# A change to a kernel

A Trainium2 kernel in raw Bass. Each change is traced through the code before it is run; then its result is given, and at the end why.

## The inputs

The reference program's inputs, by name, type and shape:

~~~text
x: float32 [2, 1024, 256]
ctx_1024: float32 [2, 77, 256]
mask_BxS2_bf0: bool [2, 77]
g_xattn: float32 [1]
g_ffn: float32 [1]
L0_xattn_wq: float32 [256, 256]
L0_xattn_bq: float32 [256]
L0_xattn_wk: float32 [256, 256]
L0_xattn_bk: float32 [256]
L0_xattn_wv: float32 [256, 256]
L0_xattn_bv: float32 [256]
L0_xattn_wo: float32 [256, 256]
L0_xattn_bo: float32 [256]
L0_ffn_Wr: float32 [256, 8]
L0_ffn_br: float32 [8]
L0_ffn_ln_g: float32 [256]
L0_ffn_ln_b: float32 [256]
L0_ffn_W1: float32 [8, 256, 1024]
L0_ffn_b1: float32 [8, 1024]
L0_ffn_W2: float32 [8, 1024, 256]
L0_ffn_b2: float32 [8, 256]
~~~

## The kernel

This version passes the check below. Parts that the changes do not touch are left out, as marked.

~~~python
from contextlib import ExitStack
import concourse.bass as bass
from concourse import mybir
F32 = mybir.dt.float32
F32R = mybir.dt.float32r
BF16 = mybir.dt.bfloat16
I32 = mybir.dt.int32
U8 = mybir.dt.uint8
ALU = mybir.AluOpType
ACT = mybir.ActivationFunctionType
AX = mybir.AxisListType
B, S, D = 2, 1024, 256
H, DH = 16, 16
LK = 77
E, F = 8, 1024
T = B * S
NT = T // 128
TPB = NT // B
NS = NT + E - 1
NC = 10
HK = H * LK
PW = 520
NEG = -1.0e30
EPS = 1e-5
ROUND = 1.5 * 2.0 ** 30
CONST_COLS = [
    ("ident", 128), ("bdm", 8), ("causal", LK),
    ("w8", 8), ("w8m", 8), ("k128", 24), ("tri8", 64), ("iota23", NS), ("iota128", 128),
    ("pcol", 1), ("p32", 1), ("t1", NT), ("mhalf", 1),
]
CONST_AT = {}
_at = 0
for _n, _w in CONST_COLS:
    CONST_AT[_n] = (_at, _at + _w)
    _at += _w
CONST_W = _at
def chunk_head(c):
    return min((128 * c) // LK, H - 3)
class Queues:
    def __init__(self, sems):
        self.sems = sems
        self.items = {k: [] for k in sems}
        self.count = {k: 0 for k in sems}
        self.level = 0
    def put(self, eng, fn, *waits, inc=True):
        self.items[eng].append((fn, [w for w in waits if w is not None], inc, self.level))
        if inc:
            self.count[eng] += 1
        return (self.sems[eng], self.count[eng])
    def emit(self, name, eng, goes_on=None, otherwise=None):
        passed = {}
        arms = []
        for fn, waits, inc, level in self.items[name]:
            while len(arms) < level:
                arms.append(eng.If(goes_on(len(arms) + 1)))
                arms[-1].__enter__()
            need = {}
            for sem, v in waits:
                if passed.get(id(sem), 0) < v and need.get(id(sem), (None, 0))[1] < v:
                    need[id(sem)] = (sem, v)
            for sem, v in need.values():
                eng.wait_ge(sem, v)
                passed[id(sem)] = v
            ins = fn(eng)
            if inc:
                ins.then_inc(self.sems[name], 1)
        while arms:
            n = len(arms)
            arms.pop().__exit__(None, None, None)
            if otherwise is not None:
                with eng.Else():
                    otherwise(eng, n)
def flamingo(nc, x, ctx_in, mask, g_x, g_f, wq, bq, wk, bk, wv, bv, wo, bo,
             Wr, br, ln_g, ln_b, W1, b1, W2, b2, consts, sel, out):
    scratch = nc.dram_tensor("rows_dram", [T, PW], F32, kind="Internal").ap()
    x_rows = x.rearrange("b s d -> (b s) d")
    out_rows = out.rearrange("b s d -> (b s) d")
    with ExitStack() as ctx:
        tiles_only = ExitStack()
        def sb(name, shape, dt=F32, to=ctx):
            return to.enter_context(nc.sbuf_tensor(name, shape, dt))
        def sbt(name, shape, dt=F32):
            return sb(name, shape, dt, tiles_only)
        def sem(name):
            return ctx.enter_context(nc.semaphore(name))
        W1s = sb("W1s", [128, E * 2048])
        W2s = sb("W2s", [128, E * 2048])
        cst = sb("cst", [128, CONST_W])
        bcol = sb("bcol", [128, 8])
        idxg = sb("idxg", [128, NS], I32)
        idxs = sb("idxs", [128, NS], I32)
        slot_e = sb("slot_e", [128, NS + 1], I32)
        ohe = sb("ohe", [128, NS], BF16)
        b96 = sb("b96", [96, F + D], BF16)
        pay = sbt("pay", [128, 3, PW])
        Kbd = sbt("Kbd", [128, B, 2, 8 * LK])
        xs = sbt("xs", [128, NT, D])
        wT = {n: sbt(f"{n}T", [128, 2, D]) for n in ("wq", "wo")}
        bob = sbt("bob", [128, D])
        brb = sbt("brb", [128, E])
        wrs = sbt("wrs", [128, 2, E])
        gx = sbt("gx", [128, 2])
        tg = sbt("tg", [128, 2])
        maskr = sbt("maskr", [128, B * LK], U8)
        valid = sbt("valid", [128, B, LK])
        vm = sbt("vm", [128, 18])
        pois = sbt("pois", [128, 2 * B])
        cz = sbt("cz", [128, 2 * B])
        vcol = sbt("vcol", [128, B])
        VB = sbt("VB", [128, B, NC, 51])
        bias0 = sbt("bias0", [128, B, LK], BF16)
        identb = sbt("identb", [128, 128], BF16)
        upperb = sbt("upperb", [128, 128], BF16)
        iotab = sbt("iotab", [128, 128], BF16)
# ... lines 115 to 118 left out
        XX = sbt("XX", [128, 4, 128])
        QT = sbt("QT", [128, 2, 128])
        mx = sbt("mx", [128, 2, H])
        Pb = sbt("Pb", [128, 2, NC * 128])
        PT = sbt("PT", [128, 2, NC, 128])
        rden = sbt("rden", [128, 2, H])
        On = sbt("On", [128, D])
        OT = sbt("OT", [128, 2, 128])
# ... lines 127 to 131 left out
        bst = xs[0:96, 0:5, :].rearrange("p t d -> p (t d)")
        at = {"W1": [W1s, 6 * 2048], "W2": [W2s, 6 * 2048]}
        def stage(w, n, parts=128):
            buf, lo = at[w]
            at[w][1] = lo + n
            return buf[0:parts, lo:lo + n]
        wr4 = {n: stage("W1", 512).rearrange("p (k d) -> p k d", k=2) for n in ("wk", "wq", "wv", "wo")}
        for n in ("wk", "wv"):
# ... lines 140 to 147 left out
        KT = stage("W2", 2 * B * LK).rearrange("p (m b k) -> p m b k", m=2, b=B)
        KV = stage("W2", 2 * B * LK).rearrange("p (m b k) -> p m b k", m=2, b=B)
        vnat = stage("W2", B * H * 17, LK).rearrange("p (b h w) -> p b h w", b=B, w=17)
        brow = stage("W2", 128, 8)
        KI = stage("W2", B * LK).rearrange("p (b k) -> p b k", b=B)
        upper = stage("W1", 128)
        def cv(name):
            a, b_ = CONST_AT[name]
            return cst[:, a:b_]
        ident = cv("ident")
        pS = ctx.enter_context(nc.psum_tensor("pS", [128, 4, 512], F32))
        pT = ctx.enter_context(nc.psum_tensor("pT", [128, 2, 512], F32))
        pA = ctx.enter_context(nc.psum_tensor("pA", [128, 512], F32))
        pB = ctx.enter_context(nc.psum_tensor("pB", [128, 512], F32))
        q = Queues({n: sem(f"s_{n}") for n in ("pe", "act", "dve", "pool", "sp")})
        put = q.put
        dsem = {}
        def load(eng, key, dst, src, *waits):
            s = dsem[key] = sem(f"d_{key}")
            put(eng, lambda e: e.dma_start(dst, src).then_inc(s, 16), *waits, inc=False)
            return (s, 16)
        def mm(o, l, r, *waits, start=True, stop=True, inc=True, skip=False):
            return put("pe", lambda e: e.matmul(o, l, r, start=start, stop=stop, skip_group_check=skip),
                       *waits, inc=inc)
        def tr(o, i, *waits, inc=True, idn=None):
            n = i.shape[0]
            idn = ident if idn is None else idn
            return put("pe", lambda e: e.transpose(o, i, idn[0:n, 0:n]), *waits, inc=inc)
        def cp(eng, o, i, *waits):
            if eng == "act":
                return put("act", lambda e: e.activation(o, i, ACT.Copy), *waits)
            return put(eng, lambda e: e.tensor_copy(o, i), *waits)
        def act(o, i, f, *waits, **kw):
            return put("act", lambda e: e.activation(o, i, f, **kw), *waits)
        def ts(eng, o, i, s1, s2, o0, o1, *waits):
            if o1 is None:
                return put(eng, lambda e: e.tensor_scalar(o, i, s1, None, o0), *waits)
            return put(eng, lambda e: e.tensor_scalar(o, i, s1, s2, o0, o1), *waits)
        def tt(eng, o, a, b_, op, *waits):
            return put(eng, lambda e: e.tensor_tensor(o, a, b_, op), *waits)
        def stt(o, a, s, b_, o0, o1, *waits):
            return put("dve", lambda e: e.scalar_tensor_tensor(out=o, in0=a, scalar=s, in1=b_, op0=o0, op1=o1),
                       *waits)
        def red(o, i, op, *waits):
            return put("dve", lambda e: e.tensor_reduce(o, i, AX.X, op), *waits)
        w_nat = {"wq": wq, "wk": wk, "wv": wv, "wo": wo}
        def load_w(eng, n):
            return load(eng, n, wr4[n], w_nat[n].rearrange("(k p) d -> p k d", p=128))
        def load_x(c):
            return load("sp", f"x{c}", xs[:, 4 * c:4 * c + 4, :],
                        x_rows[512 * c:512 * c + 512, :].rearrange("(t p) d -> p t d", p=128))
        d_w, d_x, d_bc = {}, {}, {}
        d_ctx = load("sp", "ctx", ctxs, ctx_in.rearrange("b k d -> k b d"))
        d_id = load("act", "id", ident, consts[:, 0:128])
        d_mr = load("act", "mr", maskr[:, :], mask.rearrange("b k -> (b k)").partition_broadcast(128))
        d_w["wk"] = load_w("sp", "wk")
        for j, (n, a) in enumerate((("bq", bq), ("bk", bk), ("lng", ln_g), ("lnb", ln_b))):
            d_bc[n] = load("sp" if j < 2 else "pool", n, brow[2 * j:2 * j + 2, :], a.rearrange("(k p) -> k p", p=128))
        bqc, bkc, lgc, lbc = (bcol[:, 2 * j:2 * j + 2] for j in range(4))
        d_w["wq"] = load_w("sp", "wq")
        d_x[0] = load_x(0)
        d_cst = load("act", "cst", cst[:, 128:CONST_W], consts[:, 128:CONST_W])
        d_w["wv"] = load_w("sp", "wv")
        d_sel = load("sp", "sel", selv, sel[0:LK, 0:NC * 128])
# ... lines 212 to 221 left out
        d_up = load("sp", "up", upper, sel[:, NC * 179:NC * 179 + 128])
        d_W1, d_W2 = [], []
        def load_expert(e_, *waits):
            d_W1.append(load("sp", f"W1_{e_}", W1s[:, 2048 * e_:2048 * e_ + 2048].rearrange("p (k f) -> p k f", k=2),
                             W1[e_].rearrange("(k p) f -> p k f", p=128), *waits))
            d_W2.append(load("sp", f"W2_{e_}", W2s[:, 2048 * e_:2048 * e_ + 2048].rearrange("p (k f) -> p k f", k=8),
                             W2[e_].rearrange("(k p) f -> p k f", p=128), *waits))
        for e_ in range(6):
            load_expert(e_)
# ... lines 231 to 237 left out
        t = ts("dve", nbc, nb, 1.0, None, ALU.max, None, t_nb)
        t_rn = put("dve", lambda e: e.reciprocal(rn, nbc), t)
        free = {"A": None, "B": None, "S0": None, "S1": None, "T0": None, "T1": None}
        bank = {"A": pA, "B": pB, "S0": pS[:, 0, :], "S1": pS[:, 2, :], "T0": pT[:, 0, :], "T1": pT[:, 1, :]}
        def w_transposed(n, bk_, eng):
            for k in range(2):
                for m in range(2):
                    t = tr(bank[bk_][:, 256 * k + 128 * m:256 * k + 128 * m + 128],
                           wr4[n][:, m, 128 * k:128 * k + 128], d_w[n], free[bk_], d_id, inc=(k == 1 and m == 1))
            dst, src = wT[n][:, :, :].rearrange("p k d -> p (k d)"), bank[bk_]
            if n == "wo":
                t_wT[n] = ts(eng, dst, src[:, :], tg[:, 0:1], None, ALU.mult, None, t, t_tg)
            else:
                t_wT[n] = cp(eng, dst, src[:, :], t)
            free[bk_] = t_wT[n]
        t_wT = {}
        for b in range(B):
            for k in range(2):
                t = tr(pA[:, 160 * k + LK * b:160 * k + LK * b + LK], ctxs[0:LK, b, 128 * k:128 * k + 128],
                       d_ctx, d_id, inc=(b == B - 1 and k == 1))
        t_ctxT = cp("act", ctxT, pA[:, 0:320].rearrange("p (k n) -> p k n", k=2)[:, :, 0:B * LK], t)
        free["A"] = t_ctxT
        w_transposed("wk", "T0", "act")
        for m in range(2):
            for k in range(2):
                t_kp = mm(pA[:, 160 * m:160 * m + B * LK], wT["wk"][:, k, 128 * m:128 * m + 128], ctxT[:, k, :],
                          t_wT["wk"], t_ctxT, free["A"], start=(k == 0), stop=(k == 1), inc=(m == 1 and k == 1))
        t = tr(pB[:, 0:8], brow, *d_bc.values(), d_id, inc=False)
        for b in range(B):
            t = tr(pB[0:LK, 32 + 32 * b:64 + 32 * b], valid[0:32, b, :], t_v, inc=(b == 1))
# ... lines 268 to 271 left out
        w_transposed("wq", "T1", "act")
        t_tg = act(tg[:, :], gx[:, :], ACT.Tanh, d_gx, d_gf)
        for m in range(2):
            t_k = ts("dve", KT[:, m, :, :].rearrange("p b k -> p (b k)"), pA[:, 160 * m:160 * m + B * LK],
# ... lines 276 to 285 left out
        t_kbd = {}
        def keys(b, m, eng):
            u = stt(KT[:, m, b, :], KI[:, b, :], kmean[:, 2 * m + b:2 * m + b + 1], KV[:, m, b, :], ALU.mult, ALU.add,
                    t_mean, t_inv)
            t_kbd[b, m] = tt(eng, Kbd[:, b, m, :].rearrange("p (j k) -> p j k", j=8),
                             KT[:, m, b, :].unsqueeze(1).broadcast_to([128, 8, LK]),
                             cv("bdm").unsqueeze(2).broadcast_to([128, 8, LK]), ALU.mult, u, d_cst)
        t_bias0 = {}
        def mask_bias(b):
            t = ts("dve", scr[:, 80:157], valid[:, b, :], -1.0, 1.0, ALU.mult, ALU.add, t_v, t_bias0.get(b - 1))
            t = tt("dve", scr[:, 160:160 + LK], scr[:, 80:157], cv("causal"), ALU.max, t, d_cst)
            t_bias0[b] = ts("dve", bias0[:, b, :], scr[:, 160:160 + LK], oma, None, ALU.mult, None, t, t_oma)
        def values():
            w_transposed("wv", "T1", "act")
            for b in range(B):
                for k in range(2):
                    t = mm(pB[0:LK, 256 * b:256 * b + 256], ctxT[:, k, LK * b:LK * b + LK], wT["wv"][:, k, :],
                           t_wT["wv"], t_ctxT, free["B"], start=(k == 0), stop=(k == 1), inc=(b == 1 and k == 1))
            t1 = None
            for b in range(B):
                u = tt("dve", vtmp, pB[0:LK, 256 * b:256 * b + 256], bvb[0:LK, :], ALU.add, t, d_bv, t1)
                free["B"] = u
                t1 = ts("dve", vnat[:, b, :, 0:16], vtmp.rearrange("p (h d) -> p h d", h=H),
                        vcol[0:LK, b:b + 1], None, ALU.mult, None, u, t_vc)
                t2 = cp("dve", vnat[:, b, :, 16:17], vcol[0:LK, b:b + 1].unsqueeze(1).broadcast_to([LK, H, 1]), t_vc)
            w_transposed("wo", "T0", "dve")
            for g in range(2):
                for c in range(5 * g, 5 * g + 5):
                    h0 = chunk_head(c)
                    t = mm(bank[f"T{g}"][:, 102 * (c - 5 * g):102 * (c - 5 * g) + 102].rearrange("p (b w) -> p b w", b=B),
                           selv[:, 128 * c:128 * c + 128], vnat[:, :, h0:h0 + 3, :].rearrange("p b h w -> p b (h w)"),
                           t2, d_sel, free[f"T{g}"], inc=(c == 5 * g + 4))
                u = tt("dve", VB[:, :, 5 * g:5 * g + 5, :],
                       bank[f"T{g}"][:, 0:510].rearrange("p (c b w) -> p b c w", c=5, b=B),
                       bmask.rearrange("p (c w) -> p c w", c=NC)[:, 5 * g:5 * g + 5, :].unsqueeze(1).broadcast_to(
                           [128, B, 5, 51]), ALU.mult, t, d_bm)
                free[f"T{g}"] = u
            return u
        def poison():
            t_pz = t_bias0[B - 1]
            for b in range(B):
                seen = scr[:, 0:LK]
                t = stt(seen, cv("causal"), 1.0, valid[:, b, :], ALU.is_lt, ALU.mult, d_cst, t_v, t_pz)
                t = red(cz[:, 2 * b:2 * b + 1], seen, ALU.add, t)
                t_pz = tt("dve", cz[:, 2 * b:2 * b + 1], cz[:, 2 * b:2 * b + 1], aall, ALU.add, t, t_a)
                t_c1 = tt("dve", cz[:, 2 * b + 1:2 * b + 2], nb[:, b:b + 1], aall, ALU.add, t_nb)
            t = put("dve", lambda e: e.reciprocal(cz[:, :], cz[:, :]), t_c1, t_pz)
            return ts("dve", pois[:, :], cz[:, :], 0.0, None, ALU.mult, None, t)
        tok = {}
        mhalf = cv("mhalf")
        rsem = [sem(f"d_row{n}") for n in range(3)]
        def ln1(i):
            j = i % 4
            t = put("dve", lambda e: e.bn_stats(st[:, j, 0:6], xs[:, i, :]), d_x[i // 4])
            t = put("dve", lambda e: e.bn_aggr(mv1[:, j, 0:2], st[:, j, 0:6]), t)
            t = ts("pool", mv1[:, j, 2:3], mv1[:, j, 1:2], EPS, None, ALU.add, None, t)
            tok["r1", i] = tt("pool", mv1[:, j, 3:4], mv1[:, j, 2:3], mhalf, ALU.pow, t, d_cst)
        def ln1b_xh(i):
            j = i % 4
            tok["xh", i] = ts("dve", xh[:, i % 2, :], xs[:, i, :], mv1[:, j, 0:1], mv1[:, j, 3:4], ALU.subtract,
                              ALU.mult, tok["r1", i], tok.get(("xT_pe", i - 2)))
        def ln1b_xb(i):
            tok["xb", i] = tt("pool", xs[:, i, :], xs[:, i, :], bob[:, :], ALU.add, tok["xh", i], t_bo)
        def xx_pe(i, j):
            parts = [(0, i, "xT_pe", xh, ("xh", i))] if i < NT else []
            parts += [(2, j, "xlT_pe", xl, ("xl", j))] if j >= 0 else []
            for at, n, key, src, made in parts:
                for k in range(2):
                    t = tr(pA[:, 128 * (at + k):128 * (at + k) + 128], src[:, n % 2, 128 * k:128 * k + 128], tok[made],
                           free["A"], inc=(k == 1))
                tok[key, n] = t
            lo, hi = 128 * parts[0][0], 128 * parts[-1][0] + 256
            u = cp("act", XX[:, :, :].rearrange("p k n -> p (k n)")[:, lo:hi], pA[:, lo:hi], t,
                   tok.get(("Q_pe", i - 1)), tok.get(("lg_pe", j - 1)))
            tok["xT", i] = tok["xlT", j] = free["A"] = u
        def q_pe(i):
            for m in range(2):
                o = (pA, bank["T0"])[m][:, 0:128]
                for k in range(2):
                    t = mm(o, wT["wq"][:, k, 128 * m:128 * m + 128], XX[:, k, :], tok["xT", i],
                           free["AT"[m] + "0"[0:m]], t_wT["wq"], start=(k == 0), stop=(k == 1), inc=(k == 1))
                tok["Q", i, m] = free["AT"[m] + "0"[0:m]] = act(
                    QT[:, m, :], o, ACT.Identity, t, t_bcol, tok.get(("S_pe", i - 1, m)), bias=bqc[:, m:m + 1])
            tok["Q_pe", i] = t
        def s_pe(i, m):
            b, first = i // TPB, i % TPB == 0
            for n in range(2):
                o = pS[:, 2 * m + n, 0:308]
                t = mm(o, QT[:, m, :], Kbd[:, b, m, 308 * n:308 * n + 308], tok["Q", i, m], free[f"S{m}"], t_kbd[b, m],
                       stop=not first, inc=(n == 1 and not first))
                if first:
                    t = mm(o.rearrange("p (h k) -> p h k", h=4), identb[:, :],
                           bias0[:, b, :].unsqueeze(1).broadcast_to([128, 4, LK]), t_idb, t_bias0[b], start=False,
                           inc=(n == 1))
            tok["S_pe", i, m] = t
        def smax(i, m):
            s4 = pS[:, 2 * m:2 * m + 2, 0:308].rearrange("p n (h k) -> p n h k", h=4)
            mxv = mx[:, i % 2, 8 * m:8 * m + 8].rearrange("p (n h) -> p n h", n=2)
            t = red(mxv, s4, ALU.max, tok["S_pe", i, m])
            p4 = Pb[:, i % 2, 616 * m:616 * m + 616].rearrange("p (n h k) -> p n h k", n=2, h=4)
            t = tt("dve", p4, s4, mxv.unsqueeze(3).broadcast_to([128, 2, 4, LK]), ALU.subtract, t,
                   tok.get(("PT_pe", i - 2)))
            free[f"S{m}"] = t
            tok["Sm", i, m] = t
        def sexp(i, m):
            p2 = Pb[:, i % 2, 616 * m:616 * m + 616]
            tok["P", i, m] = act(p2, p2, ACT.Exp, tok["Sm", i, m], scale=0.25)
        def pt_pe(i, g):
            bk_ = ("T0", "T1", "T0")[g]
            cs = range(4 * g, min(4 * g + 4, NC))
            for c in cs:
                n = min(128, HK - 128 * c)
                last = min(128 * c + 127, HK - 1)
                t = tr(bank[bk_][0:n, 128 * (c - 4 * g):128 * (c - 4 * g) + 128], Pb[:, i % 2, 128 * c:128 * c + n],
                       tok["P", i, 0 if last < 616 else 1], free[bk_], inc=(c == cs[-1]))
            if g == 2:
                tok["PT_pe", i] = t
            w = tok.get(("PV_pe", i - 2))
            if g < 2:
                u = cp("act", PT[:, i % 2, 4 * g:4 * g + 4, :].rearrange("p c n -> p (c n)"), bank[bk_][:, :], t, w)
            else:
                cp("act", PT[:, i % 2, 8, :], bank[bk_][:, 0:128], t, w)
                u = cp("act", PT[0:80, i % 2, 9, :], bank[bk_][0:80, 128:256], t, w)
            tok["PT", i, g] = free[bk_] = u
        def pv_pe(i):
            b = i // TPB
            for c in range(NC):
                n = min(128, HK - 128 * c)
                h0 = chunk_head(c)
                t = mm(pB[:, 17 * h0:17 * h0 + 51], PT[0:n, i % 2, c, :], VB[0:n, b, c, :], tok["PT", i, c // 4],
                       free["B"], t_vb, start=(c == 0), stop=(c == NC - 1), inc=(c == NC - 1), skip=True)
            tok["PV_pe", i] = t
        def norm(i):
            t = tok["PV_pe", i]
            o3 = pB[:, 0:272].rearrange("p (h w) -> p h w", h=H)
            t = ts("dve", rden[:, i % 2, :].unsqueeze(2), o3[:, :, 16:17], 1e-30, None, ALU.max, None, t)
            t = put("dve", lambda e: e.reciprocal(rden[:, i % 2, :], rden[:, i % 2, :]), t)
            tok["On", i] = free["B"] = tt(
                "dve", On[:, :].rearrange("p (h d) -> p h d", h=H), o3[:, :, 0:16],
                rden[:, i % 2, :].unsqueeze(2).broadcast_to([128, H, 16]), ALU.mult, t, tok.get(("OT_pe", i - 1)))
        def ot_pe(i):
            for k in range(2):
                t = tr(pA[:, 128 * k:128 * k + 128], On[:, 128 * k:128 * k + 128], tok["On", i], free["A"],
                       inc=(k == 1))
            tok["OT_pe", i] = t
            tok["OT", i] = free["A"] = cp("act", OT[:, :, :].rearrange("p k n -> p (k n)"), pA[:, 0:256], t,
                                          tok.get(("pr_pe", i - 1)))
        def pr_pe(i):
            for k in range(2):
                t = mm(pB[:, 0:256], OT[:, k, :], wT["wo"][:, k, :], tok["OT", i], free["B"], t_wT["wo"],
                       start=(k == 0), stop=(k == 1), inc=(k == 1))
            tok["pr_pe", i] = t
        def resid(i):
# ... lines 439 to 443 left out
            tok["x2", i] = t
            t0 = put("dve", lambda e: e.bn_stats(st[:, j, 0:6], x2), t)
            t = put("dve", lambda e: e.bn_aggr(mv2[:, j, 0:2], st[:, j, 0:6]), t0)
            t = ts("pool", mv2[:, j, 2:3], mv2[:, j, 1:2], EPS, None, ALU.add, None, t)
            t_r1 = tt("pool", mv2[:, j, 3:4], mv2[:, j, 2:3], mhalf, ALU.pow, t)
# ... lines 449 to 454 left out
        def x2row(i):
            b, first = i // TPB, i % TPB == 0
            pc = pois[:, 2 * b + (0 if first else 1):2 * b + (1 if first else 2)]
            tok["px2", i] = act(pay[:, i % 3, 256:512], xs[:, i, :], ACT.Identity, tok["x2", i], t_pois,
                                tok.get(("row", i - 3)), bias=pc)
        def xlrow(i):
            tok["xl", i] = ts("dve", xl[:, i % 2, :], xs[:, i, :], mv2[:, i % 4, 0:1], mv2[:, i % 4, 3:4], ALU.subtract,
                              ALU.mult, tok["rp", i], tok.get(("xlT_pe", i - 2)), tok.get(("z", i - 2)))
        def zrow(i):
            tok["z", i] = act(pay[:, i % 3, 0:256], xl[:, i % 2, :], ACT.Copy, tok["r2", i], tok["xl", i],
                              tok.get(("row", i - 3)), scale=mv2[:, i % 4, 6:7])
        def rt_pe(i):
            o = bank["T1"][:, 0:E]
            for k in range(2):
                t = mm(o, XX[:, 2 + k, :], wrs[:, k, :], tok["xlT", i], free["T1"], d_wr, start=(k == 0),
                       stop=(k == 1), inc=(k == 1))
            tok["lg_pe", i] = t
            tok["lg", i] = free["T1"] = tt("dve", Lg[:, i % 2, 0, :], o, brb[:, :], ALU.add, t, d_br,
                                           tok.get(("gate", i - 2)))
        def router(i):
            L0, L1, L2, L3 = (Lg[:, i % 2, n, :] for n in range(4))
            t = red(L3[:, 0:1], L0, ALU.max, tok["lg", i])
            t = ts("dve", L0, L0, L3[:, 0:1], None, ALU.subtract, None, t)
            tok["L0", i] = t
            t = stt(L2, L0, 0.0, cv("w8"), ALU.is_equal, ALU.mult, t)
            t = red(L3[:, 2:3], L2, ALU.max, t)
            t = stt(L3[:, 3:4], L3[:, 2:3], 8.0, L3[:, 2:3], ALU.is_lt, ALU.mult, t)
            tok["oh", i] = ts("dve", oh[:, i, :], cv("w8m"), L3[:, 3:4], None, ALU.is_equal, None, t)
        def gexp(i):
            tok["ge", i] = act(Lg[:, i % 2, 1, :], Lg[:, i % 2, 0, :], ACT.Exp, tok["L0", i],
                               accum_out=Lg[:, i % 2, 3, 1:2])
        def gate(i):
            L3, p = Lg[:, i % 2, 3, :], pay[:, i % 3, :]
            t = put("dve", lambda e: e.reciprocal(L3[:, 4:5], L3[:, 1:2]), tok["ge", i])
            t = ts("dve", p[:, 512:513], L3[:, 4:5], tg[:, 1:2], None, ALU.mult, None, t, tok.get(("row", i - 3)))
            tok["gate", i] = t
            s = rsem[i % 3]
            put("pool", lambda e: e.dma_start(scratch[128 * i:128 * i + 128, :], p).then_inc(s, 16), t,
                tok["z", i], tok["px2", i], t_pad, inc=False)
            tok["row", i] = (s, 16 * (i // 3 + 1))
# ... lines 495 to 501 left out
        ln1(2)
        t_bo = ts("pool", bob[:, :], bob[:, :], tg[:, 0:1], None, ALU.mult, None, d_bo, t_tg)
        ln1b_xb(0)
        xx_pe(0, -1)
        q_pe(0)
        def biases(step):
            if step == 0:
                t = put("pool", lambda e: e.memset(bst, 0.0), tok["px2", 4], tok["xl", 4])
                for g in range(3):
                    rows = bst[32 * g:32 * g + E, :]
                    tok["b", g] = [load("sp", f"b1_{g}", rows[:, 0:F], b1, t), load("sp", f"b2_{g}", rows[:, F:F + D], b2, t)]
            if step == 1:
                tok["b96"] = cp("act", b96[:, :], bst, *(d for g in range(3) for d in tok["b", g]))
                for g in (1, 2):
                    r = slice(32 * g, 32 * g + 32)
                    tok["b", g] = tt("dve", bst[r, :], bst[r, :], b96[r, :], ALU.subtract, tok["b96"])
            if step in (2, 3):
                for g in range(step - 1, 3):
                    r = slice(32 * g, 32 * g + 32)
                    tok["b", g] = cp("act", b96[r, :], bst[r, :], tok["b", g])
                    if step == 2 and g == 2:
                        tok["b", g] = tt("dve", bst[r, :], bst[r, :], b96[r, :], ALU.subtract, tok["b", g])
        for n in range(NT + 3):
            if n in (8, 11, 13, 15):
                biases((8, 11, 13, 15).index(n))
            here, prev, att, rtr = n < NT, 0 <= n - 1 < NT, 0 <= n - 2 < NT, 0 <= n - 3 < NT
            if here:
                s_pe(n, 0)
                smax(n, 0)
            if att:
                ot_pe(n - 2)
            if here:
                sexp(n, 0)
                s_pe(n, 1)
                smax(n, 1)
            if n == 0:
                ln1b_xh(1)
                t_vb = values()
                sexp(0, 1)
                ln1b_xb(1)
                keys(1, 0, "pool")
                keys(1, 1, "pool")
                mask_bias(1)
                t_pois = poison()
                t_iob = cp("pool", iotab[:, :], cv("iota128"), d_cst)
                t_one = put("pool", lambda e: e.memset(onesb[:, :], 1.0))
                t_pad = put("pool", lambda e: e.memset(pay[:, :, 513:PW], 0.0))
                t_upb = cp("pool", upperb[:, :], upper, d_up)
            if att:
# ... lines 551 to 555 left out
                router(n - 4)
            if prev:
                pt_pe(n - 1, 0)
                pt_pe(n - 1, 1)
            if n + 1 < NT or rtr:
                xx_pe(n + 1, n - 3)
            if prev:
                pt_pe(n - 1, 2)
            if n + 2 < NT:
                ln1b_xh(n + 2)
                ln1b_xb(n + 2)
            if att:
                xlrow(n - 2)
            if 0 < n < NT:
                sexp(n, 1)
            if rtr:
                zrow(n - 3)
            if att:
                x2row(n - 2)
            if 0 <= n - 4:
                gexp(n - 4)
            if prev:
                pv_pe(n - 1)
                norm(n - 1)
            if 0 <= n - 4:
                gate(n - 4)
            if n + 1 < NT:
                q_pe(n + 1)
            if rtr:
                rt_pe(n - 3)
        router(NT - 1)
        gexp(NT - 1)
        gate(NT - 1)
        for e_ in (6, 7):
            load_expert(e_, t_vb, t_upb, t_pois, t_bias0[1], t_kbd[1, 1], t_kbd[0, 1], *t_wT.values())
        t_oh = tok["oh", NT - 1]
        rk = pS[:, 0, 0:128].rearrange("p (i e) -> p i e", e=E)
        cnt = pT[:, 0, 0:E]
        for i in range(NT):
            t = mm(cnt, onesb[:, :], oh[:, i, :], t_oh, t_one, free["T0"], start=(i == 0), stop=(i == NT - 1),
                   inc=(i == NT - 1))
        t_cnt = t
        t = mm(rk, upperb[:, :], oh[:, :, :], t_upb, free["S0"], stop=False, inc=False, skip=True)
# ... lines 599 to 631 left out
        R = XX[:, :, :].rearrange("p b c -> p (b c)").bitcast(BF16)[:, 0:NT * 2 * NS].rearrange(
            "p (i v s) -> p i v s", v=2, s=NS)
        t_R0 = act(R[:, :, 0, :], ohs, ACT.Copy, t_ohs, tok["Q_pe", NT - 1], tok["lg_pe", NT - 1], scale=cv("pcol"))
        t_R1 = tt("pool", R[:, :, 1, :], ohs, cv("t1").unsqueeze(2).broadcast_to([128, NT, NS]), ALU.mult, t_ohs,
                  tok["Q_pe", NT - 1], tok["lg_pe", NT - 1])
        ohr = Pb[:, 1, :].bitcast(BF16)[:, 0:NT * 128].rearrange("p (i r) -> p i r", r=128)
        ids = pT[:, 1, 0:2 * NS]
        for i in range(NT):
            t = ts("dve", ohr[:, i, :], iotab[:, :], rr[:, i:i + 1], None, ALU.is_equal, None, t_rr, t_iob,
                   tok["PT_pe", NT - 1])
            t_ids = mm(ids, ohr[:, i, :], R[:, i, :, :].rearrange("p v s -> p (v s)"), t, t_R0, t_R1, free["T1"],
                       start=(i == 0), stop=(i == NT - 1))
        idf, emp = dsp[:, 160:160 + NS], dsp[:, 192:192 + NS]
        idp = dsp[:, 224:224 + 2 * NS]
        t = cp("dve", idp, ids, t_ids)
        free["T1"] = t
        free["T0"] = t
        t = stt(idf, idp[:, NS:2 * NS], 128.0, idp[:, 0:NS], ALU.mult, ALU.add, t)
        t_ig = ts("dve", idxg[:, :], idf, -128.0, 0.0, ALU.add, ALU.max, t)
        t = ts("dve", emp, idf, 128.0, 8192.0, ALU.is_lt, ALU.mult, t)
        t_is = stt(idxs[:, :], idf, -128.0, emp, ALU.add, ALU.add, t)
        cs = w0[:, 1072:1072 + NS * E].rearrange("p (s e) -> p s e", e=E)
        t = tt("dve", cs, ends.unsqueeze(1).broadcast_to([128, NS, E]),
               cv("iota23").unsqueeze(2).broadcast_to([128, NS, E]), ALU.is_le, t_ends)
        ef = dsp[:, 96:96 + NS]
        t = red(ef, cs, ALU.add, t)
        t_ef = ts("dve", ef, ef, float(E - 1), None, ALU.min, None, t)
        cp("dve", slot_e[:, NS:NS + 1], ends[:, E - 1:E], t_ends)
        t_se = cp("dve", slot_e[:, 0:NS], ef, t_ef)
        t_ohe = ts("dve", ohe[0:96, :], ef[0:96, :], cv("p32")[0:96, :], None, ALU.is_equal, None, t_ef)
        free["S0"], free["S1"] = t_rank, None
        tiles_only.close()
        zin = [sb(f"zin{n}", [128, PW]) for n in range(6)]
        NZ = len(zin)
        yo = sb("yo", [128, 2, D])
        hA = [sb(f"hA{n}", [128, 512]) for n in range(3)]
        znf = sb("znf", [128, D])
        hT = [sb(f"hT{n}", [128, F], F32R) for n in range(2)]
        zn = [[sb(f"zn{n}{a}", [128, D], F32R) for n in range(2)] for a in range(2)]
        W1p = [[[sb(f"W1p{a}{k}{n}", [128, 512], F32R) for n in range(2)] for k in range(2)] for a in range(2)]
        W2p = [[sb(f"W2p{a}{c}", [128, D], F32R) for c in range(8)] for a in range(2)]
        regs = {}
        gsem = [sem(f"d_g{n}") for n in range(NZ)]
        osem = [sem(f"d_o{n}") for n in range(2)]
        def gather(s):
            put("pool", lambda e: e.indirect_dma_start(
                zin[s % NZ][:, :], None, scratch, bass.IndirectOffsetOnAxis(ap=idxg[:, s:s + 1], axis=0)
            ).then_inc(gsem[s % NZ], 16), t_ig, *last_row, tok.get(("y", s - NZ)), tok.get(("zT_pe", s - NZ)),
                tok["S_pe", NT - 1, 1], inc=False)
            tok["g", s] = (gsem[s % NZ], 16 * (s // NZ + 1))
        tiles_done = [tok["px2", NT - 1], tok["xl", NT - 1], tok["z", NT - 1], tok["xlT_pe", NT - 1], tok["pr_pe", NT - 1],
                      tok["PV_pe", NT - 1], tok["OT_pe", NT - 1], tok["lg_pe", NT - 1], tok["xb", NT - 1], t_ids, t_ohe,
                      t_is, t_se, tok["b", 1], tok["b", 2]]
        def zT_pe(s):
            for k in range(2):
                t = tr(pA[:, 128 * k:128 * k + 128], zin[s % NZ][:, 128 * k:128 * k + 128], tok["g", s], free["A"],
                       inc=(k == 1))
            tok["zT_pe", s] = t
            for k in range(2):
                u = act(znf[:, 128 * k:128 * k + 128], pA[:, 128 * k:128 * k + 128], ACT.Identity, t,
                        tok.get(("zl", s - 1)), t_ids, scale=lgc[:, k:k + 1], bias=lbc[:, k:k + 1])
            free["A"] = u
            hi, lo = (v[:, :] for v in zn[s % 2])
            t = cp("pool", hi, znf[:, :], u, tok.get(("h_pe", s - 2, 1)), t_ids)
            tok["zl", s] = tt("pool", lo, znf[:, :], hi, ALU.subtract, t)
        def reg(name, s):
            def ld(e):
                regs[name, s] = e.value_load(slot_e[0:1, s:s + 1], min_val=0, max_val=E - 1)
            put(name, ld, t_se, inc=False)
        def high_low(s, n, W, at, w, hi, lo, low_by, first, *waits):
            done = tiles_done if s == 0 else []
            def src(name):
                return W[:, bass.ds(regs[name, s] * 2048 + at, w)]
            t = put("act", lambda e: e.activation(hi, src("act"), ACT.Copy), *waits, *done, *(first if s == 0 else []))
            return put(low_by, lambda e: e.tensor_tensor(lo, src(low_by), hi, ALU.subtract), t, *waits, *done,
                       *(first if s == 0 else []))
        def split_W1(s, n):
            if n == 0:
                for name in ("act", "dve", "pool"):
                    reg(name, s)
            for k in range(2):
                tok["W1", s, n, k] = high_low(s, n, W1s, 1024 * k + 512 * n, 512, W1p[0][k][n][:, :], W1p[1][k][n][:, :],
                                              ("dve", "pool")[k], d_W1, tok.get(("h_pe", s - 1, n)))
        def split_W2(s):
            for c in range(8):
                tok["W2", s, c] = high_low(s, c, W2s, 256 * c, 256, W2p[0][c][:, :], W2p[1][c][:, :], "dve", d_W2,
                                           tok.get(("y_pe", s - 1, c // 4)))
        def h_pe(s, n):
            o = pS[:, 2 * (s % 2) + n, :]
            mm(o, ohe[0:96, s:s + 1].broadcast_to([96, 128]), b96[:, 512 * n:512 * n + 512], t_ohe, tok["b", 1],
               tok["b", 2], free[f"h{s % 2}{n}"], stop=False, inc=False)
            for k in range(2):
                for a, b_ in ((0, 0), (0, 1), (1, 0)):
                    t = mm(o, zn[s % 2][a][:, 128 * k:128 * k + 128], W1p[b_][k][n][:, :], tok["zl", s],
                           tok["W1", s, n, k], start=False, stop=(k == 1 and a == 1), inc=(k == 1 and a == 1))
            tok["h_pe", s, n] = t
        def h_relu(s, n):
            o, w = pS[:, 2 * (s % 2) + n, :], hA[(2 * s + n) % 3][:, :]
            was = tok.get(("hT_pe", (2 * s + n - 3) // 2, (2 * s + n - 3) % 2))
            if n == 0:
                u = act(w, o, ACT.Relu, tok["h_pe", s, n], was, t_ids)
            else:
                u = ts("dve", w, o, 0.0, None, ALU.max, None, tok["h_pe", s, n], was, t_ids)
            tok["h", s, n] = free[f"h{s % 2}{n}"] = u
        def hT_pe(s, n):
            bk_ = f"T{n}"
            for c in range(4):
                t = tr(bank[bk_][:, 128 * c:128 * c + 128], hA[(2 * s + n) % 3][:, 128 * c:128 * c + 128],
                       tok["h", s, n], free[bk_], inc=(c == 3))
            tok["hT_pe", s, n] = t
            hi, lo = (v[:, 512 * n:512 * n + 512] for v in hT)
            u = cp("act", hi, bank[bk_], t, tok.get(("y_pe", s - 1, n)), t_ids)
            tok["hT", s, n] = free[bk_] = tt("dve", lo, bank[bk_], hi, ALU.subtract, u)
        def y_pe(s):
            o = pB[:, 0:256]
            mm(o, ohe[0:96, s:s + 1].broadcast_to([96, 128]), b96[:, F:F + D], t_ohe, free["B"], stop=False, inc=False)
            for c in range(8):
                for a, b_ in ((0, 0), (0, 1), (1, 0)):
                    t = mm(o, hT[a][:, 128 * c:128 * c + 128], W2p[b_][c][:, :], tok["hT", s, c // 4],
                           tok["W2", s, c], start=False, stop=(c == 7 and a == 1), inc=(c % 4 == 3 and a == 1))
                if c % 4 == 3:
                    tok["y_pe", s, c // 4] = t
            zi = zin[s % NZ]
            tok["y", s] = free["B"] = stt(yo[:, s % 2, :], o, zi[:, 512:513], zi[:, 256:512], ALU.mult, ALU.add, t,
                                          tok.get(("o", s - 2)))
            put("pool", lambda e: e.indirect_dma_start(
                out_rows, bass.IndirectOffsetOnAxis(ap=idxs[:, s:s + 1], axis=0), yo[:, s % 2, :], None,
                bounds_check=T - 1, oob_is_err=False).then_inc(osem[s % 2], 16), tok["y", s], t_is, inc=False)
# ... lines 760 to 764 left out
        split_W1(0, 0)
        zT_pe(0)
        split_W1(0, 1)
        h_pe(0, 0)
        h_pe(0, 1)
        h_relu(0, 0)
        h_relu(0, 1)
        split_W1(1, 0)
        zT_pe(1)
        split_W1(1, 1)
        used = {}
        def load_used(name):
            def ld(e):
                used[name] = e.value_load(slot_e[0:1, NS:NS + 1], min_val=NT, max_val=NS)
            return ld
        for name in ("pe", "act", "dve", "pool"):
            put(name, load_used(name), t_se, inc=False)
        for s in range(NS):
            q.level = max(0, s - NT + 1)
            if s + 1 < NS:
                h_pe(s + 1, 0)
            split_W2(s)
            hT_pe(s, 0)
            if s + 2 < NS:
                split_W1(s + 2, 0)
            if s + 1 < NS:
                h_pe(s + 1, 1)
            hT_pe(s, 1)
            if s + 1 < NS:
                h_relu(s + 1, 0)
                h_relu(s + 1, 1)
            if s + 2 < NS:
                zT_pe(s + 2)
                split_W1(s + 2, 1)
            if s + 4 < NS:
                gather(s + 4)
            y_pe(s)
        put("pool", lambda e: e.nop(), tok["o", NS - 1], tok["o", NS - 2], inc=False)
        def goes_on(name):
            return lambda n: used[name] > NT + n - 1
        def no_more(e, n):
            for s in (NT + n - 3, NT + n - 2):
                e.wait_ge(*tok["o", s])
            for s in range(NT + n - 1, min(NT + n + 3, NS)):
                e.wait_ge(*tok["g", s])
        block = ctx.enter_context(nc.Block())
        @block.sync
        def _(e):
            q.emit("sp", e)
        @block.gpsimd
        def _(e):
            q.emit("pool", e, goes_on("pool"), no_more)
        @block.scalar
        def _(e):
            q.emit("act", e, goes_on("act"))
        @block.vector
        def _(e):
            q.emit("dve", e, goes_on("dve"))
        @block.tensor
        def _(e):
            q.emit("pe", e, goes_on("pe"))
def constants():
    import numpy as np
    c = np.zeros((128, CONST_W), np.float32)
    p = np.arange(128)
    def put(name, v):
        a, b_ = CONST_AT[name]
        c[:, a:b_] = v
    put("ident", np.eye(128))
    put("bdm", (p[:, None] // 16) == np.arange(8)[None, :])
    bm = np.zeros((128, NC, 3, 17))
    sel = np.zeros((128, NC * 179 + 128), np.float32)
    for ch in range(NC):
        for r in range(128):
            row = 128 * ch + r
            if row < HK:
                bm[r, ch, row // LK - chunk_head(ch), :] = 1
                sel[row % LK, row] = 1
    sel[:, NC * 128:NC * 179] = bm.reshape(128, -1)
# ... lines 844 to 854 left out
    put("mhalf", -0.5)
    return c, sel
_INS = ["x", "ctx_1024", "mask_BxS2_bf0", "g_xattn", "g_ffn", "L0_xattn_wq", "L0_xattn_bq", "L0_xattn_wk",
        "L0_xattn_bk", "L0_xattn_wv", "L0_xattn_bv", "L0_xattn_wo", "L0_xattn_bo", "L0_ffn_Wr", "L0_ffn_br",
        "L0_ffn_ln_g", "L0_ffn_ln_b", "L0_ffn_W1", "L0_ffn_b1", "L0_ffn_W2", "L0_ffn_b2"]
def kernel(**inputs):
# ... lines 861 to 868 left out
    for name, a in named:
        arrays[f"in_{name}_dram"] = a
        args.append(nc.dram_tensor(f"in_{name}_dram", a.shape, _mybir.dt.from_np(a.dtype), kind="ExternalInput").ap())
    args.append(nc.dram_tensor("out_0_dram", (B, S, D), F32, kind="ExternalOutput").ap())
    flamingo(nc, *args)
    r = _run(nc, [arrays], core_ids=[0])
    return r.results[0]["out_0_dram"]
~~~

## The check

Each version is built for the chip and then run in the instruction-level simulator with its race detector on. The run must end, and the outputs must be finite and agree with the reference within bounds. A version can fail by a data race, a semaphore race, a deadlock, NaN or inf, wrong values, a read of memory that it has not written, or a refusal by the build. The simulator fills memory that was never written with NaN and refuses most reads of bytes that still belong to an earlier tile. The race detector takes semaphore waits and drains, with what follows from them, as order. Queue order serves between TensorE's matmuls and transposes, except in the row-tile case below; on another engine it does not order a compute instruction's write after an earlier compute instruction's read, whatever the distance. It also counts as data races, when nothing orders them, two engines on one PSUM bank and 32-partition quadrant, reads included; two matmuls from different row tiles of one tiling mode into one bank and quadrant; and two Pool instructions in which different Q7 cores both read or both write the same 16 partitions, the cores being counted from each operand's start partition. A wait on an engine's compute instruction covers its earlier compute instructions. Most reads of SBUF or PSUM bytes last written under another tensor's name are refused, padding included.

## Change 1, to the kernel above

~~~diff
--- before.py
+++ after.py
@@ -42,28 +42,48 @@
         self.items = {k: [] for k in sems}
         self.count = {k: 0 for k in sems}
         self.level = 0
+        self.only_if = None
     def put(self, eng, fn, *waits, inc=True):
-        self.items[eng].append((fn, [w for w in waits if w is not None], inc, self.level))
+        self.items[eng].append((fn, [w for w in waits if w is not None], inc, self.level, self.only_if))
         if inc:
             self.count[eng] += 1
         return (self.sems[eng], self.count[eng])
-    def emit(self, name, eng, goes_on=None, otherwise=None):
+    def emit(self, name, eng, goes_on=None, otherwise=None, holds=None, tick=None):
         passed = {}
         arms = []
-        for fn, waits, inc, level in self.items[name]:
+        ticked = 0
+        def run(items):
+            for fn, waits, inc, *_ in items:
+                need = {}
+                for sem, v in waits:
+                    if passed.get(id(sem), 0) < v and need.get(id(sem), (None, 0))[1] < v:
+                        need[id(sem)] = (sem, v)
+                for sem, v in need.values():
+                    eng.wait_ge(sem, v)
+                    passed[id(sem)] = v
+                ins = fn(eng)
+                if inc:
+                    ins.then_inc(self.sems[name], 1)
+        items, at = self.items[name], 0
+        while at < len(items):
+            level, only_if = items[at][3:]
             while len(arms) < level:
                 arms.append(eng.If(goes_on(len(arms) + 1)))
                 arms[-1].__enter__()
-            need = {}
-            for sem, v in waits:
-                if passed.get(id(sem), 0) < v and need.get(id(sem), (None, 0))[1] < v:
-                    need[id(sem)] = (sem, v)
-            for sem, v in need.values():
-                eng.wait_ge(sem, v)
-                passed[id(sem)] = v
-            ins = fn(eng)
-            if inc:
-                ins.then_inc(self.sems[name], 1)
+            end = at
+            while end < len(items) and items[end][3:] == (level, only_if):
+                end += 1
+            if only_if is None:
+                run(items[at:end])
+            else:
+                before = dict(passed)
+                with eng.If(holds(only_if)):
+                    run(items[at:end])
+                passed = before
+                with eng.Else():
+                    tick(eng, ticked).then_inc(self.sems[name], sum(i[2] for i in items[at:end]))
+                ticked += 1
+            at = end
         while arms:
             n = len(arms)
             arms.pop().__exit__(None, None, None)
@@ -90,6 +110,7 @@
         idxg = sb("idxg", [128, NS], I32)
         idxs = sb("idxs", [128, NS], I32)
         slot_e = sb("slot_e", [128, NS + 1], I32)
+        slot_new = sb("slot_new", [128, NS], I32)
         ohe = sb("ohe", [128, NS], BF16)
         b96 = sb("b96", [96, F + D], BF16)
         pay = sbt("pay", [128, 3, PW])
@@ -522,8 +543,6 @@
                     if step == 2 and g == 2:
                         tok["b", g] = tt("dve", bst[r, :], bst[r, :], b96[r, :], ALU.subtract, tok["b", g])
         for n in range(NT + 3):
-            if n in (8, 11, 13, 15):
-                biases((8, 11, 13, 15).index(n))
             here, prev, att, rtr = n < NT, 0 <= n - 1 < NT, 0 <= n - 2 < NT, 0 <= n - 3 < NT
             if here:
                 s_pe(n, 0)
@@ -574,6 +593,8 @@
                 x2row(n - 2)
             if 0 <= n - 4:
                 gexp(n - 4)
+            if n in (8, 13, 14, 15):
+                biases((8, 13, 14, 15).index(n))
             if prev:
                 pv_pe(n - 1)
                 norm(n - 1)
@@ -657,6 +678,7 @@
         t = red(ef, cs, ALU.add, t)
         t_ef = ts("dve", ef, ef, float(E - 1), None, ALU.min, None, t)
         cp("dve", slot_e[:, NS:NS + 1], ends[:, E - 1:E], t_ends)
+        put("dve", lambda e: e.tensor_tensor(slot_new[:, 1:NS], ef[:, 1:NS], ef[:, 0:NS - 1], ALU.not_equal), t_ef)
         t_se = cp("dve", slot_e[:, 0:NS], ef, t_ef)
         t_ohe = ts("dve", ohe[0:96, :], ef[0:96, :], cv("p32")[0:96, :], None, ALU.is_equal, None, t_ef)
         free["S0"], free["S1"] = t_rank, None
@@ -666,6 +688,7 @@
         yo = sb("yo", [128, 2, D])
         hA = [sb(f"hA{n}", [128, 512]) for n in range(3)]
         znf = sb("znf", [128, D])
+        ticks = [sb(f"ticks{n}", [128, 3 * NS]) for n in range(3)]
         hT = [sb(f"hT{n}", [128, F], F32R) for n in range(2)]
         zn = [[sb(f"zn{n}{a}", [128, D], F32R) for n in range(2)] for a in range(2)]
         W1p = [[[sb(f"W1p{a}{k}{n}", [128, 512], F32R) for n in range(2)] for k in range(2)] for a in range(2)]
@@ -697,6 +720,8 @@
         def reg(name, s):
             def ld(e):
                 regs[name, s] = e.value_load(slot_e[0:1, s:s + 1], min_val=0, max_val=E - 1)
+                if s:
+                    regs[name, s, "new"] = e.value_load(slot_new[0:1, s:s + 1], min_val=0, max_val=1)
             put(name, ld, t_se, inc=False)
         def high_low(s, n, W, at, w, hi, lo, low_by, first, *waits):
             done = tiles_done if s == 0 else []
@@ -709,13 +734,17 @@
             if n == 0:
                 for name in ("act", "dve", "pool"):
                     reg(name, s)
+            q.only_if = s or None
             for k in range(2):
                 tok["W1", s, n, k] = high_low(s, n, W1s, 1024 * k + 512 * n, 512, W1p[0][k][n][:, :], W1p[1][k][n][:, :],
-                                              ("dve", "pool")[k], d_W1, tok.get(("h_pe", s - 1, n)))
+                                              "pool" if n == k == 1 else "dve", d_W1, tok.get(("h_pe", s - 1, n)))
+            q.only_if = None
         def split_W2(s):
+            q.only_if = s or None
             for c in range(8):
                 tok["W2", s, c] = high_low(s, c, W2s, 256 * c, 256, W2p[0][c][:, :], W2p[1][c][:, :], "dve", d_W2,
                                            tok.get(("y_pe", s - 1, c // 4)))
+            q.only_if = None
         def h_pe(s, n):
             o = pS[:, 2 * (s % 2) + n, :]
             mm(o, ohe[0:96, s:s + 1].broadcast_to([96, 128]), b96[:, 512 * n:512 * n + 512], t_ohe, tok["b", 1],
@@ -786,6 +815,7 @@
             split_W2(s)
             hT_pe(s, 0)
             if s + 2 < NS:
+                zT_pe(s + 2)
                 split_W1(s + 2, 0)
             if s + 1 < NS:
                 h_pe(s + 1, 1)
@@ -794,7 +824,6 @@
                 h_relu(s + 1, 0)
                 h_relu(s + 1, 1)
             if s + 2 < NS:
-                zT_pe(s + 2)
                 split_W1(s + 2, 1)
             if s + 4 < NS:
                 gather(s + 4)
@@ -807,19 +836,27 @@
                 e.wait_ge(*tok["o", s])
             for s in range(NT + n - 1, min(NT + n + 3, NS)):
                 e.wait_ge(*tok["g", s])
+        def holds(name):
+            return lambda s: regs[name, s, "new"] > 0
+        def tick_act(e, n):
+            return e.activation(ticks[0][0:1, n:n + 1], cst[0:1, 0:1], ACT.Copy)
+        def tick_dve(e, n):
+            return e.memset(ticks[1][0:1, n:n + 1], 0.0)
+        def tick_pool(e, n):
+            return e.memset(ticks[2][:, n:n + 1], 0.0)
         block = ctx.enter_context(nc.Block())
         @block.sync
         def _(e):
             q.emit("sp", e)
         @block.gpsimd
         def _(e):
-            q.emit("pool", e, goes_on("pool"), no_more)
+            q.emit("pool", e, goes_on("pool"), no_more, holds("pool"), tick_pool)
         @block.scalar
         def _(e):
-            q.emit("act", e, goes_on("act"))
+            q.emit("act", e, goes_on("act"), None, holds("act"), tick_act)
         @block.vector
         def _(e):
-            q.emit("dve", e, goes_on("dve"))
+            q.emit("dve", e, goes_on("dve"), None, holds("dve"), tick_dve)
         @block.tensor
         def _(e):
             q.emit("pe", e, goes_on("pe"))
~~~

### Trace

1. Hunks in order.
- `Queues`: items gain `only_if`. A run of equal `(level, only_if)` goes inside `If(holds)`. The `Else` arm issues one `tick` that increments the engine semaphore by the run's total, and `passed` is restored after the `If`.
- New `slot_new` [128, NS] I32, allocated before `tiles_only.close()`.
- `biases` moves to n = 8, 13, 14, 15, later in the loop body (`bst`, `b96`).
- A DVE `not_equal` writes `slot_new[:, 1:NS]`.
- New `ticks` 3 × [128, 69] F32, allocated after `tiles_only.close()`.
- `reg` loads `slot_new[0:1, s]` for s > 0.
- `split_W1` and `split_W2` become conditional for s > 0. The low part of (n=0, k=1) moves from pool to dve.
- `zT_pe(s+2)` moves ahead of `split_W1(s+2, 0)`.
- `holds` and `tick_*` are passed to `emit`.

2. `slot_new`. The writer waits on `t_ef` and precedes `t_se` on DVE. `reg` waits on `t_se`, and a wait covers the engine's earlier instructions. Column 0 is never written and `if s:` never loads it. An I32 output from F32 DVE inputs already occurs in `t_ig`; all operands are SBUF from partition 0. Each engine loads register s in `split_W1(s, 0)`, before its first `holds(s)`. This closes on `t_se`.

3. Semaphore totals. The group sizes are:
- act: `split_W1` 2, `split_W2` 8.
- dve: n=0 gives 2, n=1 gives 1, W2 gives 8.
- pool: 1, for n=1 only.

The `Else` arm adds the same total, so the counts agree in both arms. Are `ticks` columns in range? Act and dve have at most 22 × 3 = 66 groups, below 69. Each tick has its own column, so no tick overwrites another.

4. Can adjacent groups merge wrongly? Merging needs equal `only_if`. On act and dve, `split_W1(s+2, 1)` carries s+2 and the next `split_W2(s+1)` carries s+1, so they stay apart. On pool, the `reg` loads and gathers lie between groups. No merge occurs.

5. Waits skipped in the `Else` arm.
- `h_pe(s-1, n)` guarded the overwrite of `W1p`, and `y_pe(s-1, ·)` guarded `W2p`. A skipped group overwrites nothing.
- A later taken group s' waits on `h_pe(s'-1, n)`, a later PE token that covers earlier readers.
- `passed = before` forces the waits to be reissued after the `If`.
- Does the read of retained weights stay ordered? `h_pe(s)` waits on the low engine's tick token, which covers that engine's earlier low write. PE already waited on that write at the slot that made it, and it follows the act high write.
- `hT_pe`'s `cp` still waits on `y_pe(s-1, n)` itself.

Values hold too. `W1p` and `W2p` are single-buffered and written in slot order, and `slot_new[s] = 0` means `ef[s] == ef[s-1]`.

6. `zT_pe(s+2)` moved earlier. It writes `zn[s%2]` after `h_pe(s, 1)`, which was issued in the previous trip. `znf` waits on `zl(s+1)`, and `pA` waits on `free["A"]`. Its gather s+2 was put at trip s−2. The first gathers are in left-out lines 760–764. Is there a cycle? The PE order is `h_pe(s+1,0)`, `hT_pe(s,0)`, `zT_pe(s+2)`, `h_pe(s+1,1)`. The last needs `W1(s+1,1,·)` from the previous trip. Act's `split_W1(s+2,0)` needs `h_pe(s+1,0)`, already issued. All waits point backwards.

7. `biases`. Step 0 at n=8 waits on `px2,4` and `xl,4`, both put at n=6. Step 1 at n=13 waits on the six loads. Steps 2 and 3 chain through `tok["b", g]`. At n=14, g=1 copies to `b96[32:64]` after the DVE subtract that read it. At n=15, g=2 waits on the second subtract. `bst[r]` and `b96[r]` start in the same quadrant. The tokens are unchanged and only the positions move.

8. `ticks` takes bytes freed by `tiles_only.close()`. Which earlier tile held them?
- New offsets, assuming reuse in allocation order: `zin` 6 × 2080 = 12480, `yo` 2048 (to 14528), `hA` 6144 (to 20672), `znf` 1024 (to 21696). `ticks` then spans about 21696–22524, 276 B each.
- Old offsets: `pay` 6240, `Kbd` 9856 (to 16096), `xs` 16384 (to 32480).
- Offset 21696 is 5600 B into `xs`, in tile 5 (5120–6144). The end lies at 6428, in tile 6.
- `bst` covers only tiles 0–4 (0–5120), so it is clear, with 480 B to spare for alignment.

9. Are the tick writes ordered after the last accesses of `xs` tiles 5 and 6? Those accesses are the DMA load, DVE `ln1`/`xh`/`resid`/`xl`, pool `xb` and act `px2`. Queue order does not cover a write after a read. The first tick on any engine is for s=1, after the unconditional s=0 group, where `done = tiles_done`.
- Act and dve: `split_W1(0,0)` waits on `px2,15`, `xl,15` and `xb,15`, which cover all earlier instructions of act, dve and pool.
- Pool: it no longer has an item in (0,0), but (0,1), k=1 carries `*done` before its first conditional group (1,1).

`ticks` is only written, never read. This closes on `done = tiles_done if s == 0`.

10. Does pool lose early coverage from the moved low part? In `zT_pe(0)`, the pool `cp` into `zn` now runs before pool's own `tiles_done` wait. It waits on `u`, an act instruction queued after act's `tiles_done` waits in `split_W1(0,0)`, so the order follows through act. The new DVE write of `W1p[1][1][0]` carries `done`, `d_W1` and `t`.

11. Tick operands. `tick_act` reads `cst[0:1, 0:1]`, part of `ident`, loaded under `d_id`. Act has waited on PE transposes that waited on `d_id`. `tick_pool` covers all 128 partitions from partition 0, so each core keeps its own 16. The Trainium skill (GPSIMD Engine Reference) says core k serves partitions 16k to 16k+15. The neighbouring pool ops also start at partition 0.

12. Do the multi-count increments race with waits? Before the first conditional, every semaphore value had one producer. Now the `Else` tick jumps the act semaphore from v to v+8 in `split_W2`.
- Can a waiter sit inside the jump while its meaning differs? The DVE lows that wait on v+1..v+8 are skipped by the same flag. PE's matmuls in `y_pe` are given the DVE tokens `W2,s,c` at intermediate values w+1..w+7, and one tick from w to w+8 meets them all.
- In each executed path one instruction is the first to reach the value. The Trainium skill (PSUM — Partial Sum Buffer) says the scalar and vector queues are strict FIFO. The increment is attached to an engine instruction, as that skill requires.
- The Trainium skill (Trainium Kernel Development and Optimization) lists compute semaphores as incrementing by 1, and these ticks add 2 and 8. It does not say whether the build or the detector rejects a larger increment, or a wait passed over by one. This stays open.

13. Registers and space. Act, dve and pool now hold two loaded values per slot (s > 0), and on act and dve the "new" value lives from trip s−2 to trip s, like `regs[name, s]`. The conditionals nest up to eight deep. The Trainium skill does not say what the limits are. The new SBUF tensors take 92 B and 828 B, and the total cannot be formed with lines left out.

14. Weighing. No unordered access, wait cycle or stale weight follows from the printed lines. The riskiest new access is the tick write into old `xs` bytes, closed by the `tiles_done` waits of the s=0 group on all three engines. The open risks, in order, are the jump increments against PE's intermediate waits (semaphore race), then register or space refusal at build. The forecast is a pass.

Verdict before the run: it passes the check (chance of passing: 60 in 100).

### Result

The version passed the check.

## Why change 1 passed

A near version failed with a data race:

~~~text
RaceCondition: Single-core race (core 0)
WRITE(W1p001) without proper synchronization with prior op READ(tg) which is Activation instruction #226, but this WRITE is only synchronized with Activation instructions through #225.
Prior Instruction I-2043 : ACT Activation out=[dt.float32@ticks_set:[[4, 1], [1, 1]]] in=[dt.float32@tg_set:[[2, 1], [1, 1]], 0, 1, 0] func=ActivationFunctionType.Copy  update:S[s_act]++1
Current Instruction I-2088 : ACT Activation out=[dt.float32r@W1p001_set:[[512, 128], [1, 512]]] in=[dt.float32@W1s_set:R[Activation_tmp_2086][[16384, 128], [1, 512]], 0, 1, 0] func=ActivationFunctionType.Copy  update:S[s_act]++1
~~~

From that version to this one (the hunks that bear on the fault; 4 others are left out):

~~~diff
--- before.py
+++ after.py
@@ -701,6 +703,4 @@
                 tok["S_pe", NT - 1, 1], inc=False)
             tok["g", s] = (gsem[s % NZ], 16 * (s // NZ + 1))
-        put("act", lambda e: e.activation(ticks[0:1, 0:1], tg[0:1, 0:1], ACT.Copy))
-        put("dve", lambda e: e.memset(ticks[0:1, 1:2], 0.0))
         tiles_done = [tok["px2", NT - 1], tok["xl", NT - 1], tok["z", NT - 1], tok["xlT_pe", NT - 1], tok["pr_pe", NT - 1],
                       tok["PV_pe", NT - 1], tok["OT_pe", NT - 1], tok["lg_pe", NT - 1], tok["xb", NT - 1], t_ids, t_ohe,
@@ -839,10 +839,10 @@
         def holds(name):
             return lambda s: regs[name, s, "new"] > 0
-        def tick_act(e):
-            return e.activation(ticks[0:1, 0:1], ticks[0:1, 0:1], ACT.Copy)
-        def tick_dve(e):
-            return e.tensor_copy(ticks[0:1, 1:2], ticks[0:1, 1:2])
-        def tick_pool(e):
-            return e.memset(ticks[:, 2:3], 0.0)
+        def tick_act(e, n):
+            return e.activation(ticks[0][0:1, n:n + 1], cst[0:1, 0:1], ACT.Copy)
+        def tick_dve(e, n):
+            return e.memset(ticks[1][0:1, n:n + 1], 0.0)
+        def tick_pool(e, n):
+            return e.memset(ticks[2][:, n:n + 1], 0.0)
         block = ctx.enter_context(nc.Block())
         @block.sync
~~~

The weak spot is any access to bytes released by `tiles_only.close()`. The check's rule decides it: outside TensorE, queue order does not order a write after an earlier read. The Trainium skill (PSUM — Partial Sum Buffer) calls the ScalarE queue strict FIFO; whether the pair does harm on a chip is not shown.

The near version seeded its tick with `e.activation(ticks[0:1, 0:1], tg[0:1, 0:1], ACT.Copy)`, which is I-2043 (#226). `tg` is an `sbt` tile and that token is not in `tiles_done`. Summing in allocation order without padding, `tg` lies at bytes 37704–37712 and `W1p001` at 36032–38080, leaving out the near version's `ticks`, whose place is not printed. I-2088, the k=0 copy of `split_W1(0, 1)`, was ordered only through #225, likely `t_R0` by way of `t_ids`.

In this version `W1p001` moves to 36860–38908 and still covers `tg`, so the layout is not the cure. The late read is gone: `tick_act` reads `cst[0:1, 0:1]`, which is never released, and writes its own column `n`. The remaining printed readers of `tg` are on dve (`gate`, `w_transposed`) and pool (`t_bo`). They precede `t_ohe` and `tok["xb", NT - 1]`, on which `done = tiles_done if s == 0` waits. The same line orders the tick writes into old `xs` bytes.

The trace in hindsight. Steps 9 and 11 decided it: tick writes follow `tiles_done`, and the tick source is `cst`.

Step 4 is false in "No merge occurs". `zT_pe(1)` puts nothing on dve, so `split_W1(1, 0)` and `split_W1(1, 1)` form one dve group of 3, giving 65 dve groups. The tick adds the sum, so this is harmless. Step 9 is also wrong that pool has no item in (0,0): `reg(name, s)` still puts pool's register load there, and only its low part is gone; the conclusion stands.

Step 8 guessed allocation order; the near version's `tg`/`W1p001` overlap fits that guess. Step 6 rested on left-out lines for the first gathers.

The result settles, for the build and the simulator only, the jump increments of step 12 and the register, nesting and space doubts of step 13.

To carry over. When a raw Bass change adds a filler or seeding instruction after a group of SBUF tensors is released, check whether its operands lie in released bytes. If they do, check that the waits of the next writer of those bytes cover it, even on the same engine.
